# A change to a kernel

A Trainium2 kernel in Tile for eight cores. Each change is traced through the code before it is run; then its result is given, and at the end why.

## The inputs

From the reference program:

~~~python
kernel_name = 'mk_xattn_ffn_d1_seqx_r4_86066b'
~~~

The reference program's inputs, by name, type and shape, before any split over the cores:

~~~text
x: bfloat16 [4, 512, 512]
ctx_1024: bfloat16 [4, 512, 256]
L0_xattn_Wq: bfloat16 [128, 256]
L0_xattn_bq: bfloat16 [128]
L0_xattn_Wk: bfloat16 [128, 256]
L0_xattn_bk: bfloat16 [128]
L0_ffn_w1: bfloat16 [2048, 512]
L0_ffn_b1: bfloat16 [2048]
L0_ffn_w2: bfloat16 [512, 2048]
L0_ffn_b2: bfloat16 [512]
~~~

## The kernel

This version passes the check below.

~~~python
from concourse import bass, mybir
from concourse.libnrt import PhysicalAddress, get_dma_mask_from_physical, logical_to_physical_core_id
from concourse.masks import make_identity
ALL = ("core_a", "core_b", "hbm")
BF = mybir.dt.bfloat16
F32 = mybir.dt.float32
ALU = mybir.AluOpType
ACTF = mybir.ActivationFunctionType
AX = mybir.AxisListType
ENG = mybir.EngineType
EPS = 1e-5
def input_shard_spec():
    return {
        "x": (("core_a", "core_b"), "hbm", None),
        "ctx_1024": (("core_a", "core_b"), None, None),
        "L0_ffn_w1": (ALL, None),
        "L0_ffn_w2": (None, ALL),
    }
def peer_phys(arm, rank):
    return logical_to_physical_core_id(arm.logical - arm.logical % 8 + rank, arm.node_id_4, trn_type="TRN2")
def route(arm, rank):
    phys = peer_phys(arm, rank)
    pa = PhysicalAddress.from_phys(phys, node_id=arm.node_id_4)
    return dict(pid=pa.pnc, routing_id=pa.rid, dma_engine_mask=get_dma_mask_from_physical(int(arm) % 128, phys))
def kernel(tc, ins, outs):
    nc = tc.nc
    G = [list(range(8))]
    x, ctx = ins["x"], ins["ctx_1024"]
    wq, wk = ins["L0_xattn_Wq"], ins["L0_xattn_Wk"]
    bq = ins["L0_xattn_bq"]
    w1, w2, b1, b2 = ins["L0_ffn_w1"], ins["L0_ffn_w2"], ins["L0_ffn_b1"], ins["L0_ffn_b2"]
    out = outs[0].rearrange("b s d -> (b s) d").rearrange("(r t p) d -> t p r d", t=2, p=128)
    V, A, P, T = nc.vector, nc.scalar, nc.gpsimd, nc.tensor
    CH = [(0, 0, 256), (0, 256, 512), (1, 0, 256), (1, 256, 512)]
    PARTS = [(0, 0, 128), (1, 0, 128), (2, 0, 64), (2, 64, 128), (3, 0, 64), (3, 64, 128)]
    with tc.sbuf_pool(name="sb", bufs=1) as sb, tc.psum_pool(name="ps", bufs=1) as psp, tc.manual_schedule():
        def bank(i, dt=F32):
            return psp.tile([128, 512 if dt == F32 else 1024], dt, name=f"bank{i}", tag=f"bank{i}")
        def S(shape, dt, name):
            return sb.tile(shape, dt, name=name)
        c_sb, wqk = S([128, 4, 256], BF, "c_sb"), S([128, 2, 256], BF, "wqk")
        w1_sb, w2_sb, x_sb = S([128, 2, 512], BF, "w1_sb"), S([128, 4, 256], BF, "w2_sb"), S([128, 2, 512], BF, "x_sb")
        brow, bqs, b2_sb = S([16, 128], BF, "brow"), S([128, 1], BF, "bqs"), S([128, 512], BF, "b2_sb")
        zw = S([128, 128], BF, "zw")
        ident, nident = S([128, 128], BF, "ident"), S([128, 128], BF, "nident")
        scl = S([128, 128], F32, "scl")
        half = S([128, 2], F32, "half")
        tiny = S([128, 2], F32, "tiny")
        asum = [S([128, 1], F32, f"asum{w}") for w in range(2)]
        asall = [S([128, 8, 1], F32, f"asall{w}") for w in range(2)]
        W1h = [S([128, 8, 256], BF, f"W1h_{i}") for i in range(2)]
        W1 = [None, S([128, 8, 512], BF, "W1_1")]
        W2 = [S([128, 8, 512], BF, f"W2_{j}") for j in range(2)]
        rT = [S([128, 4, 128], BF, f"rT{m}") for m in range(2)]
        ys = [S([128, 8, b - a], BF, f"ys{i}") for i, (t, a, b) in enumerate(CH)]
        cv = ctx[0].rearrange("(t p) c -> p t c", p=128)
        A.dma_start(out=c_sb[:, 2:4, :], in_=cv[:, 2:4, :])
        nc.sync.dma_start(out=c_sb[:, 0:2, :], in_=cv[:, 0:2, :])
        A.dma_start(out=wqk[:, 1, :], in_=wk[:, :])
        nc.sync.dma_start(out=wqk[:, 0, :], in_=wq[:, :])
        xv = x[0].rearrange("(t p) d -> p t d", p=128)
        nc.sync.dma_start(out=x_sb[:, 0, :], in_=xv[:, 0, :])
        nc.sync.dma_start(out=w1_sb[:], in_=w1.rearrange("(j p) d -> p j d", p=128))
        nc.sync.dma_start(out=x_sb[:, 1, :], in_=xv[:, 1, :])
        nc.sync.dma_start(out=w2_sb[:], in_=w2.rearrange("(o p) f -> p o f", p=128))
        nc.sync.dma_start(out=brow[:], in_=b1.rearrange("(t p) -> t p", p=128))
        nc.sync.dma_start(out=b2_sb[:], in_=b2.rearrange("(o p) -> o p", o=1).broadcast_to([128, 512]))
        V.memset(zw[:], 0.0)
        V.memset(tiny[:], 0.0)
        make_identity(nc, ident[:])
        P.dma_start(out=bqs[:], in_=bq.rearrange("(p o) -> p o", o=1))
        nel = 2048 * 512
        V.memset(scl[:], 0.5 / nel)
        V.memset(half[:], -0.5)
        V.tensor_scalar(out=nident[:], in0=ident[:], scalar1=-1.0, scalar2=None, op0=ALU.mult)
        A.activation(out=tiny[:, 1:2], in_=tiny[:, 0:1], func=ACTF.Exp)
        misc = bank(7)
        hp0 = bank(6)
        warm = hp0[:, 0:128]
        wkp, b1p = misc[:, 128:130], misc[:, 144:160]
        thp = [misc[:, 160:168], misc[:, 168:176]]
        def heat(n):
            for _ in range(n):
                T.matmul(warm, lhsT=zw[:], rhs=zw[:], start=True, stop=True)
        def tr(dst, src):
            T.transpose(out=dst, in_=src, identity=ident[:])
        with tc.collective(
            replica_groups=G,
            shared_outs=[t[:] for t in (*asall, *W1h, W1[1], *W2, *rT, *ys)],
            sems=11 + len(PARTS),
        ) as cc:
            s = cc.sems
            pat = "R p f -> S p R f"
            heat(19)
            ct = S([128, 2, 512], BF, "ct")
            def ctrans(h):
                ctp = bank(4 * h, BF)
                ctv = ctp[:, 0:512].rearrange("p (c n) -> p c n", c=2)
                for c in range(2):
                    for t in range(2):
                        tr(ctv[:, c, t * 128 : (t + 1) * 128], c_sb[:, 2 * h + t, c * 128 : (c + 1) * 128])
                V.tensor_copy(out=ct[:, :, h * 256 : h * 256 + 256], in_=ctv)
            ctrans(0)
            ctrans(1)
            mp, up = [bank(1), bank(2)], [bank(3), None]
            msb = [S([128, 256], BF, f"msb{c}") for c in range(2)]
            for c in range(2):
                T.matmul(
                    mp[c][:, 0:256], lhsT=wqk[:, 0, c * 128 : (c + 1) * 128], rhs=wqk[:, 1, :], start=True, stop=True
                )
                (A.copy, V.tensor_copy)[c](out=msb[c][:], in_=mp[c][:, 0:256])
            for c in range(2):
                T.matmul(
                    wkp[:, c : c + 1], lhsT=wqk[:, 1, c * 128 : (c + 1) * 128], rhs=bqs[:], start=True, stop=True
                )
            wkb = S([128, 2], F32, "wkb")
            V.tensor_copy(out=wkb[:], in_=wkp)
            heat(4)
            st = S([128, 2, 2, 6], F32, "st")
            mvx = S([128, 2, 2], F32, "mvx")
            V.bn_stats(out=st[:, 0, 0, :], in_=x_sb[:, 0, 0:256])
            V.bn_stats(out=st[:, 0, 1, :], in_=x_sb[:, 0, 256:512])
            up[1] = bank(4)
            for arm in tc.SwitchCoreId([ENG.PE], n=128):
                h = arm.logical % 2
                for m in range(2):
                    for e_ in range(2):
                        for c in range(2):
                            T.matmul(
                                up[m][:, e_ * 128 : (e_ + 1) * 128], lhsT=msb[c][:, e_ * 128 : (e_ + 1) * 128],
                                rhs=ct[:, c, (2 * h + m) * 128 : (2 * h + m + 1) * 128], start=(c == 0), stop=(c == 1),
                            )
            junk = S([128, 1024], BF, "junk")
            def abs_sum(w, src):
                A.activation(out=junk[:], in_=src, func=ACTF.Abs, accum_out=asum[w][:])
            def exchange_sums(w):
                cc.remote_dma_broadcast_einops(asall[w][:], asum[w][:], remote_sem=s[w], repeat=pat)
                cc.wait_inc(s[w], 16, acquire=[asall[w][:]])
            uT = S([128, 2, 2, 128], BF, "uT")
            for m in range(2):
                V.tensor_tensor(
                    out=uT[:, m], in0=up[m][:, 0:256].rearrange("p (e q) -> p e q", e=2),
                    in1=wkb[:].rearrange("p (e o) -> p e o", o=1).broadcast_to([128, 2, 128]), op=ALU.add,
                )
            V.bn_stats(out=st[:, 1, 0, :], in_=x_sb[:, 1, 0:256])
            abs_sum(0, w1_sb[:].rearrange("p j d -> p (j d)"))
            exchange_sums(0)
            abs_sum(1, w2_sb[:].rearrange("p o f -> p (o f)"))
            exchange_sums(1)
            e = [bank(0), bank(1)]
            for m in range(2):
                for c in range(2):
                    T.matmul(e[m][:], lhsT=uT[:, m, c, :], rhs=ct[:, c, :], start=(c == 0), stop=(c == 1))
            xtp = bank(5, BF)
            xT = S([128, 4, 256], BF, "xT")
            for n in range(4):
                for t in range(2):
                    tr(xtp[:, n * 256 + t * 128 : n * 256 + (t + 1) * 128], x_sb[:, t, n * 128 : (n + 1) * 128])
            nmax, ssum, rsum = S([128, 2], F32, "nmax"), S([128, 2], F32, "ssum"), S([128, 2], F32, "rsum")
            pe_ = [S([128, 512], BF, f"pe{m}") for m in range(2)]
            pn = [S([128, 512], BF, f"pn{m}") for m in range(2)]
            pT = [S([128, 4, 128], BF, f"pT{m}") for m in range(2)]
            for m in range(2):
                V.tensor_reduce(out=nmax[:, m : m + 1], in_=e[m][:], axis=AX.X, op=ALU.max, negate=True)
                A.activation(
                    out=pe_[m][:], in_=e[m][:], func=ACTF.Exp, bias=nmax[:, m : m + 1], scale=1.0,
                    accum_out=ssum[:, m : m + 1],
                )
            A.copy(out=xT[:].rearrange("p n l -> p (n l)"), in_=xtp[:])
            V.bn_stats(out=st[:, 1, 1, :], in_=x_sb[:, 1, 256:512])
            T.matmul(b1p, lhsT=brow[:], rhs=ident[0:16, 0:16], start=True, stop=True)
            b1T = S([128, 16], F32, "b1T")
            r2p = bank(4, BF)
            for j in range(2):
                for o in range(4):
                    tr(r2p[:, (j * 4 + o) * 128 : (j * 4 + o + 1) * 128], w2_sb[:, o, j * 128 : (j + 1) * 128])
            r2T = S([128, 1024], BF, "r2T")
            A.activation(out=tiny[:, 1:2], in_=scl[:, 0:1], func=ACTF.Sqrt)
            T.matmul(thp[0], lhsT=scl[:], rhs=asall[0][:].rearrange("p r c -> p (r c)"), start=True, stop=True)
            heat(9)
            th = [S([128, 1], F32, f"th{w}") for w in range(2)]
            trs = [S([128, 1], F32, f"trs{w}") for w in range(2)]
            def scale_p(m):
                V.tensor_scalar(out=pn[m][:], in0=pe_[m][:], scalar1=rsum[:, m : m + 1], scalar2=None, op0=ALU.mult)
            def ptrans(m):
                ptp = bank(2 + m, BF)
                for n in range(4):
                    tr(ptp[:, n * 128 : (n + 1) * 128], pn[m][:, n * 128 : (n + 1) * 128])
                V.tensor_copy(out=pT[m][:].rearrange("p n m -> p (n m)"), in_=ptp[:, 0:512])
            gl = [[[S([128, 512], BF, f"gl{w}{i}{j}") for j in range(2)] for i in range(2)] for w in range(2)]
            q = [[S([128, 512], BF, f"q{w}_{j}") for j in range(2)] for w in range(2)]
            raw = [w1_sb[:].rearrange("p j d -> p (j d)"), w2_sb[:].rearrange("p o f -> p (o f)")]
            def qgt(w, j):
                c = slice(j * 512, j * 512 + 512)
                V.tensor_scalar(out=gl[w][0][j][:], in0=raw[w][:, c], scalar1=th[w][:], scalar2=None, op0=ALU.is_gt)
            def qlt(w, j):
                c = slice(j * 512, j * 512 + 512)
                V.tensor_scalar(
                    out=gl[w][1][j][:], in0=raw[w][:, c], scalar1=-1.0, scalar2=th[w][:], op0=ALU.mult, op1=ALU.is_gt
                )
            def qtrans(w, j, b, ks=(0, 1, 2, 3)):
                qp = bank(b)
                for k in ks:
                    for i, idn in enumerate((ident, nident)):
                        T.matmul(
                            qp[:, k * 128 : (k + 1) * 128], lhsT=gl[w][i][j][:, k * 128 : (k + 1) * 128], rhs=idn[:],
                            start=(i == 0), stop=(i == 1),
                        )
                return qp
            def wsend(dst, src, sem):
                cc.remote_dma_broadcast_einops(dst[:], src[:], remote_sem=sem, repeat=pat)
                cc.wait_inc(sem, 16, acquire=[dst[:]])
            vx, rx, sx = S([128, 2], F32, "vx"), S([128, 2], F32, "rx"), S([128, 2], F32, "sx")
            ex, nb = S([128, 2], F32, "ex"), S([128, 2], F32, "nb")
            V.reciprocal(out=rsum[:, 0:1], in_=ssum[:, 0:1])
            V.bn_aggr(out=mvx[:, 0, :], in_=st[:, 0])
            scale_p(0)
            V.bn_aggr(out=mvx[:, 1, :], in_=st[:, 1])
            V.tensor_reduce(out=trs[0][:], in_=thp[0], axis=AX.X, op=ALU.add)
            V.reciprocal(out=rsum[:, 1:2], in_=ssum[:, 1:2])
            V.tensor_scalar(out=vx[:], in0=mvx[:, :, 1], scalar1=EPS, scalar2=None, op0=ALU.add)
            scale_p(1)
            P.tensor_tensor(out=rx[:], in0=vx[:], in1=half[:], op=ALU.pow)
            ptrans(0)
            T.matmul(thp[1], lhsT=scl[:], rhs=asall[1][:].rearrange("p r c -> p (r c)"), start=True, stop=True)
            heat(2)
            V.tensor_scalar(out=th[0][:], in0=trs[0][:], scalar1=0.5e-8, scalar2=None, op0=ALU.max)
            V.tensor_reduce(out=trs[1][:], in_=thp[1], axis=AX.X, op=ALU.add)
            V.tensor_scalar(out=ex[:], in0=vx[:], scalar1=EPS, scalar2=None, op0=ALU.mult)
            V.tensor_tensor(out=sx[:], in0=vx[:], in1=rx[:], op=ALU.mult)
            ptrans(1)
            for arm in tc.SwitchCoreId([ENG.Pool]):
                me = arm.logical % 8
                for m in range(2):
                    cc.remote_dma(rT[m][:], pT[m][:], remote_sem=s[6 + m], local_sem=s[8], **route(arm, me ^ 1))
            for m in range(2):
                cc.wait_inc(s[6 + m], 16, acquire=[rT[m][:]])
            xs = [S([128, 512], BF, f"xs{t}") for t in range(2)]
            def scale_x(t):
                V.tensor_scalar(out=xs[t][:], in0=x_sb[:, t, :], scalar1=sx[:, t : t + 1], scalar2=None, op0=ALU.mult)
            for j in range(2):
                qgt(0, j)
                qlt(0, j)
                if j == 0:
                    scale_x(0)
            scale_x(1)
            def qsend1(j, i=0):
                if j == 0:
                    qp = qtrans(0, 0, 5, (2 * i, 2 * i + 1))
                    c = slice(i * 256, i * 256 + 256)
                    A.copy(out=q[0][0][:, c], in_=qp[:, c])
                    wsend(W1h[i], q[0][0][:, c], s[9 + i])
                else:
                    qp = qtrans(0, 1, 7)
                    A.copy(out=q[0][1][:], in_=qp[:])
                    wsend(W1[1], q[0][1], s[3])
            V.tensor_tensor(out=nb[:], in0=mvx[:, :, 0], in1=rx[:], op=ALU.mult)
            V.tensor_copy(out=b1T[:], in_=b1p)
            V.tensor_scalar(out=th[1][:], in0=trs[1][:], scalar1=0.5e-8, scalar2=None, op0=ALU.max)
            z = [[bank(0), bank(2)], [bank(1), bank(3)]]
            stz = S([128, 2, 2, 6], F32, "stz")
            mvz, rz = S([128, 2, 2], F32, "mvz"), S([128, 2], F32, "rz")
            zc = [[S([128, 256], BF, f"zc{t}{m}") for m in range(2)] for t in range(2)]
            dz = [S([128, 128], BF, f"dz{t}") for t in range(2)]
            xnT = [[S([128, 2, 128], BF, f"xnT{t}{i}") for i in range(2)] for t in range(2)]
            def mcols(ap, m):
                return ap.rearrange("p (h g c) -> p h g c", h=2, g=2)[:, :, m, :]
            def zv(t, m):
                return z[t][m][:, 0:256].rearrange("p (h c) -> p h c", h=2)
            def zmm(h, src, t, m, start, stop=False):
                for n in range(4):
                    T.matmul(
                        zv(t, m)[:, h], lhsT=xT[:, n, t * 128 : (t + 1) * 128], rhs=src[m][:, n, :],
                        start=(start and n == 0), stop=(stop and n == 3), skip_group_check=True,
                    )
            def zown():
                for arm in tc.SwitchCoreId([ENG.PE], n=128):
                    for m in range(2):
                        for t in range(2):
                            zmm(arm.logical % 2, pT, t, m, True)
            def zskip(t):
                for m in range(2):
                    T.matmul(
                        zv(t, m), lhsT=ident[:], rhs=mcols(xs[t][:], m), start=False, stop=False, skip_group_check=True
                    )
            def zpeer(t):
                for arm in tc.SwitchCoreId([ENG.PE], n=128):
                    for m in range(2):
                        zmm(1 - arm.logical % 2, rT, t, m, False, True)
            def bnz(t, m):
                V.bn_stats(out=stz[:, t, m, :], in_=z[t][m][:, 0:256])
            def ln_head(t):
                V.bn_aggr(out=mvz[:, t, :], in_=stz[:, t])
                A.activation(
                    out=rz[:, t : t + 1], in_=mvz[:, t, 1:2], func=ACTF.Sqrt, bias=ex[:, t : t + 1], scale=1.0
                )
            def center(t, m, on_dve=False):
                o = zc[t][m][:].rearrange("p (h c) -> p h c", h=2)
                if on_dve:
                    V.tensor_scalar(
                        out=o, in0=zv(t, m), scalar1=mvz[:, t, 0:1], scalar2=-1.0, op0=ALU.subtract, op1=ALU.mult
                    )
                else:
                    A.activation(out=o, in_=zv(t, m), func=ACTF.Identity, bias=mvz[:, t, 0:1], scale=-1.0)
            def ln_diag(t):
                V.reciprocal(out=rz[:, t : t + 1], in_=rz[:, t : t + 1])
                V.tensor_scalar(out=dz[t][:], in0=nident[:], scalar1=rz[:, t : t + 1], scalar2=None, op0=ALU.mult)
            def ln_trans(t, banks):
                tp = [bank(b) for b in banks]
                for k in (0, 2, 1, 3):
                    T.matmul(
                        tp[k // 2][:, k % 2 * 128 : (k % 2 + 1) * 128], lhsT=zc[t][k % 2][:, k // 2 * 128 : (k // 2 + 1) * 128],
                        rhs=dz[t][:], start=True, stop=True,
                    )
                for i in range(2):
                    (A.copy if (t, i) == (0, 0) else V.tensor_copy)(
                        out=xnT[t][i][:].rearrange("p k l -> p (k l)"), in_=tp[i][:, 0:256]
                    )
            heat(4)
            zown()
            A.copy(out=r2T[:, 0:512], in_=r2p[:, 0:512])
            qsend1(0, 0)
            zskip(0)
            A.copy(out=r2T[:, 512:1024], in_=r2p[:, 512:1024])
            zpeer(0)
            bnz(0, 0)
            qsend1(0, 1)
            bnz(0, 1)
            zskip(1)
            zpeer(1)
            ln_head(0)
            center(0, 0)
            center(0, 1, True)
            ln_diag(0)
            bnz(1, 0)
            bnz(1, 1)
            qsend1(1)
            ln_trans(0, (4, 5))
            ln_head(1)
            for m in range(2):
                center(1, m)
            A.activation(out=tiny[:, 1:2], in_=tiny[:, 0:1], func=ACTF.Gelu)
            hT = S([128, 2, 16, 128], BF, "hT")
            def w1t(j, r, k):
                if j == 0:
                    return W1h[k // 2][:, r, k % 2 * 128 : (k % 2 + 1) * 128]
                return W1[1][:, r, k * 128 : (k + 1) * 128]
            def mm1(t, j, gs, banks, split=False, between=None):
                hp = [hp0 if b == "hp0" else bank(b) for b in banks]
                for ks in ((0, 1), (2, 3)) if split else ((0, 1, 2, 3),):
                    for i, g in enumerate(gs):
                        for r in range(4):
                            if between is not None and ks == (2, 3) and i == 0 and r == 2:
                                between()
                            for k in ks:
                                T.matmul(
                                    hp[i][:, r * 128 : (r + 1) * 128], lhsT=w1t(j, g * 4 + r, k),
                                    rhs=xnT[t][k // 2][:, k % 2, :], start=(k == 0 and (r == 0 or not split)), stop=(k == 3),
                                    skip_group_check=True,
                                )
                for i, g in enumerate(gs):
                    for q_ in range(4):
                        r = g * 4 + q_
                        A.activation(
                            out=hT[:, t, j * 8 + r, :], in_=hp[i][:, q_ * 128 : (q_ + 1) * 128], func=ACTF.Gelu,
                            bias=b1T[:, r * 2 + j : r * 2 + j + 1], scale=1.0,
                        )
            def mm2(c, j):
                t, a, b = CH[c]
                for r in range(8):
                    T.matmul(
                        y[c][:, 0 : b - a], lhsT=hT[:, t, j * 8 + r, :], rhs=W2[j][:, r, a:b],
                        start=(j == 0 and r == 0), stop=(j == 1 and r == 7),
                    )
            def addy(c):
                t, a, b = CH[c]
                V.tensor_add(out=ys[c][:, 0], in0=y[c][:, 0 : b - a], in1=x1b[:, t, a:b])
            def emit(parts):
                for arm in tc.SwitchCoreId([ENG.Pool, ENG.SP, ENG.Activation]):
                    me = arm.logical % 8
                    for i in parts:
                        c, p0, p1 = PARTS[i]
                        t, a, b = CH[c]
                        if me:
                            cc.remote_dma(ys[c][p0:p1, me], ys[c][p0:p1, 0], remote_sem=s[11 + i], **route(arm, 0))
                        else:
                            n = sum(
                                get_dma_mask_from_physical(peer_phys(arm, r), int(arm) % 128).bit_count()
                                for r in range(1, 8)
                            )
                            cc.wait_inc(s[11 + i], n, acquire=[ys[c][p0:p1, 1:8]])
                            (A if p0 else nc.sync).dma_start(out=out[t][p0:p1, :, a:b], in_=ys[c][p0:p1])
            def qsend2(j):
                V.tensor_sub(out=q[1][j][:], in0=gl[1][0][j][:], in1=gl[1][1][j][:])
                wsend(W2[j], q[1][j], s[4 + j])
            def second_tile():
                raw[1] = r2T[:]
                ln_diag(1)
                qgt(1, 0)
                qlt(1, 0)
                ln_trans(1, (4, 7))
            mm1(0, 0, (0, 1), ("hp0", 5), split=True, between=second_tile)
            qsend2(0)
            qgt(1, 1)
            qlt(1, 1)
            qsend2(1)
            mm1(1, 0, (0,), (7,))
            mm1(1, 0, (1,), (4,))
            seen = [t[:] for t in (*asall, *rT, *W1h, W1[1], *W2)]
            cc.wait_inc(s[8], 32, acquire_for_writing=[pT[0][:], pT[1][:]], block_collective=True)
            x1b = S([128, 2, 512], F32, "x1b")
            b2m = S([128, 2, 512], F32, "b2m")
            for t in range(2):
                V.tensor_scalar(
                    out=b2m[:, t, :], in0=b2_sb[:], scalar1=nb[:, t : t + 1], scalar2=None, op0=ALU.subtract
                )
                for m in range(2):
                    V.scalar_tensor_tensor(
                        out=mcols(x1b[:, t, :], m), in0=zv(t, m), scalar=rx[:, t : t + 1],
                        in1=mcols(b2m[:, t, :], m), op0=ALU.mult, op1=ALU.add,
                    )
            mm1(0, 1, (0,), (6,))
            mm1(0, 1, (1,), (5,))
            y = [bank(0), bank(2)]
            mm1(1, 1, (0,), (7,))
            mm2(0, 0)
            mm2(1, 0)
            mm1(1, 1, (1,), (4,))
            mm2(0, 1)
            addy(0)
            mm2(1, 1)
            addy(1)
            nc.sync.keepalive_nop([nc.sync.lower_ap(t) for t in seen])
            emit((0, 1))
            y += [bank(1), bank(3)]
            mm2(2, 0)
            mm2(2, 1)
            addy(2)
            mm2(3, 0)
            mm2(3, 1)
            addy(3)
            emit((2, 3, 4, 5))
~~~

## The check

Each version is built for the chip and then run in the instruction-level simulator with its race detector on. The run must end, and the outputs must be finite and agree with the reference within bounds. A version can fail by a data race, a semaphore race, a deadlock, NaN or inf, wrong values, a read of memory that it has not written, or a refusal by the build. The simulator fills memory that was never written with NaN and refuses most reads of bytes that still belong to an earlier tile. Tile gives a tile its slot at its first write; tiles of one tag take their slots in the order in which the code first writes them, while other ready work may be reordered; a deadlock over slots is found when the kernel is built. The race detector takes semaphore waits and drains, with what follows from them, as order. Queue order serves between TensorE's matmuls and transposes, except in the row-tile case below; on another engine it does not order a compute instruction's write after an earlier compute instruction's read, whatever the distance. It also counts as data races, when nothing orders them, two engines on one PSUM bank and 32-partition quadrant, reads included; two matmuls from different row tiles of one tiling mode into one bank and quadrant; and two Pool instructions in which different Q7 cores both read or both write the same 16 partitions, the cores being counted from each operand's start partition. A wait on an engine's compute instruction covers its earlier compute instructions. Most reads of SBUF or PSUM bytes last written under another tensor's name are refused, padding included.

## Change 1, to the kernel above

~~~diff
--- before.py
+++ after.py
@@ -254,9 +254,6 @@
                     qp = qtrans(0, 1, 7)
                     A.copy(out=q[0][1][:], in_=qp[:])
                     wsend(W1[1], q[0][1], s[3])
-            V.tensor_tensor(out=nb[:], in0=mvx[:, :, 0], in1=rx[:], op=ALU.mult)
-            V.tensor_copy(out=b1T[:], in_=b1p)
-            V.tensor_scalar(out=th[1][:], in0=trs[1][:], scalar1=0.5e-8, scalar2=None, op0=ALU.max)
             z = [[bank(0), bank(2)], [bank(1), bank(3)]]
             stz = S([128, 2, 2, 6], F32, "stz")
             mvz, rz = S([128, 2, 2], F32, "mvz"), S([128, 2], F32, "rz")
@@ -316,16 +313,15 @@
                     (A.copy if (t, i) == (0, 0) else V.tensor_copy)(
                         out=xnT[t][i][:].rearrange("p k l -> p (k l)"), in_=tp[i][:, 0:256]
                     )
-            heat(4)
             zown()
-            A.copy(out=r2T[:, 0:512], in_=r2p[:, 0:512])
             qsend1(0, 0)
             zskip(0)
-            A.copy(out=r2T[:, 512:1024], in_=r2p[:, 512:1024])
+            A.copy(out=r2T[:], in_=r2p[:])
             zpeer(0)
             bnz(0, 0)
             qsend1(0, 1)
             bnz(0, 1)
+            V.tensor_copy(out=b1T[:], in_=b1p)
             zskip(1)
             zpeer(1)
             ln_head(0)
@@ -339,6 +335,8 @@
             ln_head(1)
             for m in range(2):
                 center(1, m)
+            V.tensor_tensor(out=nb[:], in0=mvx[:, :, 0], in1=rx[:], op=ALU.mult)
+            V.tensor_scalar(out=th[1][:], in0=trs[1][:], scalar1=0.5e-8, scalar2=None, op0=ALU.max)
             A.activation(out=tiny[:, 1:2], in_=tiny[:, 0:1], func=ACTF.Gelu)
             hT = S([128, 2, 16, 128], BF, "hT")
             def w1t(j, r, k):
@@ -367,11 +365,15 @@
                         )
             def mm2(c, j):
                 t, a, b = CH[c]
-                for r in range(8):
-                    T.matmul(
-                        y[c][:, 0 : b - a], lhsT=hT[:, t, j * 8 + r, :], rhs=W2[j][:, r, a:b],
-                        start=(j == 0 and r == 0), stop=(j == 1 and r == 7),
-                    )
+                for i in range(2) if c == 3 else (None,):
+                    o, c0, c1 = (y[3][i][:, 0:128], a + i * 128, a + i * 128 + 128) if c == 3 else (y[c][:, 0:256], a, b)
+                    for r in range(8):
+                        T.matmul(
+                            o, lhsT=hT[:, t, j * 8 + r, :], rhs=W2[j][:, r, c0:c1],
+                            start=(j == 0 and r == 0), stop=(j == 1 and r == 7),
+                        )
+                    if c == 3 and j == 1:
+                        V.tensor_add(out=ys[c][:, 0, c0 - a : c1 - a], in0=o, in1=x1b[:, t, c0:c1])
             def addy(c):
                 t, a, b = CH[c]
                 V.tensor_add(out=ys[c][:, 0], in0=y[c][:, 0 : b - a], in1=x1b[:, t, a:b])
@@ -404,7 +406,7 @@
             qgt(1, 1)
             qlt(1, 1)
             qsend2(1)
-            mm1(1, 0, (0,), (7,))
+            mm1(1, 0, (0,), (7,), split=True)
             mm1(1, 0, (1,), (4,))
             seen = [t[:] for t in (*asall, *rT, *W1h, W1[1], *W2)]
             cc.wait_inc(s[8], 32, acquire_for_writing=[pT[0][:], pT[1][:]], block_collective=True)
@@ -432,11 +434,11 @@
             addy(1)
             nc.sync.keepalive_nop([nc.sync.lower_ap(t) for t in seen])
             emit((0, 1))
-            y += [bank(1), bank(3)]
+            y += [bank(1), (bank(3), bank(6))]
             mm2(2, 0)
             mm2(2, 1)
             addy(2)
             mm2(3, 0)
             mm2(3, 1)
-            addy(3)
             emit((2, 3, 4, 5))
+            nc.sync.keepalive_nop([nc.sync.lower_ap(ys[c][p0:p1, 1:8]) for c, p0, p1 in PARTS])
~~~

### Trace

1. The hunks, in order.
 - (a) The `nb`, `b1T` and `th[1]` computations leave their place before `z`. They touch `mvx`, `rx`, `trs[1]`, and `b1p` inside `misc` (tag bank7).
 - (b) `heat(4)` before `zown()` goes (PE, `hp0`, bank 6). The two half copies of `r2p` (bank 4) into `r2T` become one, after `zskip(0)`. `b1T` is now copied after `bnz(0, 1)`.
 - (c) `nb` and `th[1]` are computed after the `center(1, m)` loop.
 - (d) `mm2` splits chunk 3 into two 128-column halves in two PSUM tiles, each with its own add into `ys[3]`.
 - (e) `mm1(1, 0, (0,), (7,))` gets `split=True`.
 - (f) `y[3]` becomes `(bank(3), bank(6))`, and `addy(3)` goes.
 - (g) A last `keepalive_nop` over `ys[c][p0:p1, 1:8]` for the six PARTS.

2. Moved reads: is anything consumed before its new producer? `th[1]` is read by `qgt(1, 0)` and `qlt(1, 0)` in `second_tile`, and by `qgt(1, 1)` and `qlt(1, 1)`. `second_tile` is called as `between` inside `mm1(0, 0, (0, 1), ("hp0", 5), ...)`, after hunk (c). `nb` is first read in the `b2m` loop, later still. `b1T` is first read by the Gelu in that first `mm1`, after `bnz(0, 1)`. Their inputs are older: `trs[1]` is reduced before `ptrans(1)`, `rx` is written by the Pool `pow`, and `mvx` by the two `bn_aggr` calls. All three consumers follow.

3. Bank 7 and the later `b1T`: can the next bank7 tile overwrite `b1p`? The next one is `qtrans(0, 1, 7)` in `qsend1(1)`. The order printed is `bnz(0, 1)`, `b1T` copy, `zskip(1)`, `zpeer(1)`, `ln_head(0)`, the centers, `ln_diag(0)`, bnz(1, ...), `qsend1(1)`. The copy therefore stands before the first write of the new tile, and the release of `misc` includes it. `thp[1]`, also in `misc`, is read earlier by `trs[1]`. VectorE does not need anything from `qsend1(1)` to reach the copy, so there is no slot cycle. Between the copy and that release PE writes nothing in bank 7, which closes the bank conflict too.

4. The single `r2T` copy: `r2p = bank(4, BF)` is [128, 1024] bf16, 2048 bytes, exactly one bank. The transposes write j*4+o = 0..7, columns 0:128 up to 896:1024, so all 1024 columns are written. `r2T` is [128, 1024] in SBUF, so the bf16 write is legal there. The next bank4 tile comes from `ln_trans(0, (4, 5))`, after the copy in code. Its reader is `raw[1] = r2T[:]` in `second_tile`, later. On ScalarE the copy now follows `qsend1(0, 0)`'s copy, which waits only for PE work already ahead of `zskip(0)`. No cycle arises.

5. Removing `heat(4)`: does anything read `warm`? Nothing does. `hp0` got its slot at `heat(19)`, and `mm1` with "hp0" starts its bank at r=0, k=0. No other instruction waited on those four matmuls.

6. `split=True` with one group: t=1, j=0, gs=(0,), hp=[bank(7)].
 - First pass, ks=(0,1): r=0, k=0 has start True; r=0, k=1 False; r=1, k=0 gives `(r == 0 or not split)` False, so no start.
 - The Trainium skill's PSUM page says `first_mm` clears the bits of the whole 2 KiB bank on the quadrants written, and that a matmul without it overwrites where the bit is clear. Output covers 128 partitions, so columns 128:256, 256:384 and 384:512 overwrite on their first k=0 write and add on k=1.
 - Second pass, ks=(2,3): r=0..3 add k=2 and 3, with stop at k=3. No later start occurs in the bank, so no partial sum is lost.
 - `between` is None, so the `between is not None` test is false.
 The old bank7 tile, `tp[1]` of `ln_trans(1, (4, 7))`, is copied into `xnT[1][1]` by VectorE before this point in code. With the split, the same sum is formed per column in a different interleave. This is correct.

7. `mm2` for c = 0, 1, 2: `for i in range(2) if c == 3 else (None,)` iterates over `(None,)`, one trip. The conditional tuple evaluates only the else branch: `y[c][:, 0:256]`, a, b. b-a is 256 in every CH entry, so the shapes match the old ones. `y` has two entries when c is 0 or 1, and `y[3]` is not touched then.

8. `mm2(3, 0)`: t=1, a=256.
 - i=0: `y[3][0][:, 0:128]`, columns 256:384, start at r=0 in bank 3, with r=1..7 adding.
 - i=1: `y[3][1][:, 0:128]`, columns 384:512, start in bank 6.
 Does the second start wipe the first open group? The zero region is one bank, and the banks differ, so it does not.
 `mm2(3, 1)`, i=0: hT index 8..15, no start, stop at r=7, then the add writes `ys[3][:, 0, 0:128]` from bank 3 with `x1b[:, 1, 256:384]`. i=1 does the same for `ys[3][:, 0, 128:256]` and `x1b[:, 1, 384:512]`. Together they cover the 256 columns that `addy(3)` covered. Each add has one PSUM and one SBUF input and a bf16 SBUF output, which is legal for VectorE. While VectorE reads bank 3, PE writes bank 6, so there is no collision.

9. Slots for y[3]: bank 3's previous tile is `z[1][1]`, last read by the t=1 `scalar_tensor_tensor` into `x1b`, before the new first write. Bank 6's previous tile is that of `mm1(0, 1, (0,), (6,))`, read by its Gelus. That tile's predecessor `hp0` has no use after the first `mm1`. First writes in tag bank6 run hp0, mm1's tile, y[3][1], which is code order. The Gelus of that tile feed hT for `mm2(0, 1)`, well ahead. No deadlock is visible.

10. `emit((2, 3, 4, 5))`: parts 4 and 5 read `ys[3][p0:p1, 0]`, written by both adds, which precede it in code. `s[11 + i]` and the counts do not change, and `sems=11 + len(PARTS)` still reaches s[16].

11. The last keepalive on core 0: the bytes `ys[c][p0:p1, 1:8]` were acquired by `cc.wait_inc(s[11 + i], n, acquire=...)`, so the SP nop follows an acquire of precisely those regions. The output DMAs also only read them. No semaphore is added by the kernel.

12. On cores 1..7 these rows receive no data: every `remote_dma` goes to `route(arm, 0)`. Is the nop then a read of unwritten memory? It computes nothing and has no output, so NaN cannot travel from it. The `ys` tiles have unique names with `bufs=1` and are in `shared_outs`, so no earlier tile's bytes lie under them. No peer writes these rows on cores 1..7, so there is nothing to race with. Whether the builder treats a nop's operand as a checked read is not printed, and the Trainium skill does not say; at build time the tile has recorded writes, the row 0 adds and the acquire in arm 0. The nop comes last, so nothing waits behind it.

13. Weighing: moved operations keep producer before consumer, the split start flags are right, and the two chunk-3 banks are free and separate. The riskiest new access is the nop's operand on cores other than 0; on core 0 it is closed by `acquire=[ys[c][p0:p1, 1:8]]`, elsewhere by the absence of any writer and of any result. The riskiest computation, the half-chunk adds, closes on `ys[c][:, 0, c0 - a : c1 - a]`. The forecast is a pass, with the nop as the remaining doubt.

Verdict before the run: it passes the check (chance of passing: 82 in 100).

### Result

The version passed the check.

## Why change 1 passed

A near version deadlocked:

~~~text
concourse.bass_interp.DeadlockException: Deadlock detected!
Tile bank7_6532 (needed by I-6533, InstMatmult from kernel.py::205) is waiting for a slot of tag 'bank7' (without tag= or offset=, a tile's tag is its name) of pool 'ps' (bufs=1); all of that tag's slots are held by bank7_152.
If the tiles on a line above must be live at the same time, raise bufs= for their tag or give some of them another tag.
Core 0, ins I-6534, InstMatmult from kernel.py::205 deadlocked waiting for instruction I-6533, InstMatmult from kernel.py::205 to start in instruction I-6534
[cut]
~~~

From that version to this one:

~~~diff
--- before.py
+++ after.py
@@ -322,4 +322,5 @@
             qsend1(0, 1)
             bnz(0, 1)
+            V.tensor_copy(out=b1T[:], in_=b1p)
             zskip(1)
             zpeer(1)
@@ -336,5 +337,4 @@
                 center(1, m)
             V.tensor_tensor(out=nb[:], in0=mvx[:, :, 0], in1=rx[:], op=ALU.mult)
-            V.tensor_copy(out=b1T[:], in_=b1p)
             V.tensor_scalar(out=th[1][:], in0=trs[1][:], scalar1=0.5e-8, scalar2=None, op0=ALU.max)
             A.activation(out=tiny[:, 1:2], in_=tiny[:, 0:1], func=ACTF.Gelu)
~~~

The change could most easily have broken in tag `bank7`, which has one slot. `misc = bank(7)` holds `b1p`, and `qsend1(1)` takes the next tile of that tag through `qtrans(0, 1, 7)`. That tile's first matmul can get the slot only after the last reader of `misc` is done.

In this version `V.tensor_copy(out=b1T[:], in_=b1p)` follows `bnz(0, 1)` and precedes `qsend1(1)`, so nothing that the copy waits for depends on the new tile.

In the near version the same copy stood after `center(1, m)` and the `nb` line. By then the code had already issued `qsend1(1)`, and `ln_trans(0, (4, 5))`, `ln_head(1)` and the t=1 centering too. The matmul needed the slot that `bank7_152` held until the copy; that tile is `misc`, the only `bank7` tile which the code writes before `qtrans(0, 1, 7)`. The copy sat on VectorE behind `ln_trans(0, ...)`'s `V.tensor_copy` into `xnT[0][1]`, which needs PE matmuls queued behind the blocked one. That closes a cycle; the message prints its slot half, "Tile bank7_6532 (needed by I-6533, InstMatmult ...) is waiting for a slot of tag 'bank7'".

The message gives the tag's one slot (`bufs=1`) and its holder; that the slot stays held until all accessors of its tile are done is how Tile releases a tile.

On a chip. No chip run of this version is shown, and a pass in the simulator leaves that open.

The trace in hindsight. The forecast was right. Step 3 decided it: it set the `b1T` copy before `qsend1(1)` and checked that the copy needs nothing from that call. No step's conclusion is false, but step 12's words "every `remote_dma` goes to `route(arm, 0)`" are too wide: that holds for the sends of `ys`, while the sends into `rT` go to `route(arm, me ^ 1)`. Step 12 left open whether the nop's operand is a checked read on cores other than 0; the passing run shows only that the build and the simulator did not refuse the nop. Step 9's slot order for `bank6` and `bank3` also held in the run. Step 13 named the nop as the riskiest access, while the near version broke at the slot which step 3 had closed.

To carry over. When a read of a PSUM tile is moved later under a one-slot tag, check that it still stands before the code's next first write to that tag, and that nothing ahead of the read on its engine needs work queued behind that write.
